# A change to a kernel

A Trainium2 kernel in Tile for eight cores. Each change is traced through the code before it is run; then its result is given, and at the end why.

## The inputs

From the reference program:

~~~python
kernel_name = 'mk_seq_postln_d1_jaxref_r8_5f2724'
_drawn_inputs = setup_float32
def setup_float32(seed: int=0):
    np.random.seed(seed)
    _w = jnp.asarray
    def _L0_attn_setup():
        import jax, jax.numpy as jnp
        import numpy as np
        D_MODEL = 128
        N_HEADS = 16
        HEAD_DIM = D_MODEL // N_HEADS
        key = jax.random.key(0)
        ks = jax.random.split(key, 5)
        x = jax.random.normal(ks[0], (2, 256, D_MODEL), dtype=jnp.float32)
        s_in = 1.0 / np.sqrt(D_MODEL)
        qkv_w = jax.random.uniform(ks[1], (3 * D_MODEL, D_MODEL), jnp.float32, -s_in, s_in)
        qkv_b = jax.random.uniform(ks[2], (3 * D_MODEL,), jnp.float32, -s_in, s_in)
        out_w = jax.random.uniform(ks[3], (D_MODEL, D_MODEL), jnp.float32, -s_in, s_in)
        out_b = jax.random.uniform(ks[4], (D_MODEL,), jnp.float32, -s_in, s_in)
        return {'x': x, 'qkv_w': qkv_w, 'qkv_b': qkv_b, 'out_w': out_w, 'out_b': out_b}
    _L0_attn_in = _L0_attn_setup()
    def _L0_ffn_setup():
        import jax, jax.numpy as jnp
        import numpy as np
        E = 8
        TOPK = 2
        def _moe_forward(x, Wg, W1, W2, W3):
            B, S, D = x.shape
            xt = x.reshape(-1, D)
            T = xt.shape[0]
            logits = xt @ Wg.T
            scores = jax.nn.softmax(logits, axis=-1)
            w, idx = jax.lax.top_k(scores, TOPK)
            w = w / (w.sum(axis=-1, keepdims=True) + 1e-20)
            cw = jnp.zeros((T, E), xt.dtype).at[jnp.arange(T)[:, None], idx].add(w)
            h = jax.nn.silu(jnp.einsum('td,ehd->teh', xt, W1)) * jnp.einsum('td,ehd->teh', xt, W3)
            out = jnp.einsum('teh,edh->ted', h, W2)
            y = jnp.einsum('te,ted->td', cw, out)
            return y.reshape(B, S, D)
        key = jax.random.key(0)
        k0, k1, k2, k3, k4 = jax.random.split(key, 5)
        B, S, D, H = (1, 256, 128, 352)
        scale = 0.02
        x = jax.random.normal(k0, (B, S, D), jnp.float32)
        Wg = jax.random.normal(k1, (E, D), jnp.float32) * scale
        W1 = jax.random.normal(k2, (E, H, D), jnp.float32) * scale
        W2 = jax.random.normal(k3, (E, D, H), jnp.float32) * scale
        W3 = jax.random.normal(k4, (E, H, D), jnp.float32) * scale
        return {'x': x, 'Wg': Wg, 'W1': W1, 'W2': W2, 'W3': W3}
    _L0_ffn_in = _L0_ffn_setup()
    _d = {'L0_attn_x': _L0_attn_in['x'], 'L0_attn_qkv_w': _L0_attn_in['qkv_w'], 'L0_attn_qkv_b': _L0_attn_in['qkv_b'], 'L0_attn_out_w': _L0_attn_in['out_w'], 'L0_attn_out_b': _L0_attn_in['out_b'], 'L0_ffn_Wg': _L0_ffn_in['Wg'], 'L0_ffn_W1': _L0_ffn_in['W1'], 'L0_ffn_W2': _L0_ffn_in['W2'], 'L0_ffn_W3': _L0_ffn_in['W3']}
    _x0 = _d['L0_attn_x']
    _d['L0_attn_x'] = jax.random.normal(jax.random.fold_in(jax.random.key(0), 1), (32, 256, 128), dtype=_x0.dtype)
    del _x0
    return _d
def setup_float32(seed=0):
    import zlib
    import numpy as np
    out = dict(_drawn_inputs(seed))
    spreads = {}
    factors = {'L0_ffn_Wg': 8.0, 'L0_ffn_W1': 8.0, 'L0_ffn_W2': 8.0, 'L0_ffn_W3': 8.0}
    for name, (base, spread) in spreads.items():
        noise = np.random.default_rng([zlib.crc32(name.encode()), seed]).standard_normal(out[name].shape)
        drawn = base * np.exp(spread * noise) if base else spread * noise
        out[name] = jnp.asarray(drawn.astype(out[name].dtype))
    for name, factor in factors.items():
        out[name] = (out[name] * factor).astype(out[name].dtype)
    return out
def setup_inputs():
    return {k: jnp.asarray(v).astype(jnp.bfloat16) for k, v in setup_float32(0).items()}
~~~

## The kernel

This version passes the check below. Parts that the changes do not touch are left out, as marked.

~~~python
import numpy as np
import ml_dtypes
import concourse.bass as bass
from concourse import mybir
from contextlib import ExitStack
F32 = mybir.dt.float32
BF = mybir.dt.bfloat16
I32 = mybir.dt.int32
U32 = mybir.dt.uint32
ACT = mybir.ActivationFunctionType
ALU = mybir.AluOpType
AX = mybir.AxisListType
ET = mybir.EngineType
NB = 4
S = 256
T_ = NB * S
D = 128
H = 16
E = 8
HID = 352
NF = 3 * E
NU = NF // 2
SCALE = 1.0 / float(np.sqrt(8.0))
SAFE = 60.0
NS = 5
EPS = 1e-5
def input_shard_spec():
    return {"L0_attn_x": (("core_a", "core_b", "hbm"), None, None)}
def _consts():
    p = np.arange(128)
    cf = np.zeros((128, 48), np.float32)
    for j in range(4):
        cf[:, j] = (p % 32) // 8 == j
# ... lines 34 to 47 left out
def kernel(tc, ins, outs):
    nc = tc.nc
    with ExitStack() as es:
        _body(tc, nc, es, ins, outs[0])
def _body(tc, nc, es, ins, out):
# ... lines 53 to 57 left out
    sb = es.enter_context(tc.tile_pool(name="sb", bufs=1))
    wk = es.enter_context(tc.tile_pool(name="wk", bufs=2))
    psm = es.enter_context(tc.tile_pool(name="psm", bufs=1, space=bass.MemoryType.PSUM))
    psa_cm = tc.tile_pool(name="psa", bufs=2, space=bass.MemoryType.PSUM)
    psa = psa_cm.__enter__()
    def big():
        return psa.tile([128, 2, 512], F32, name="big", tag="big", bufs=2)
    turn = [0, 0, True]
    def slot(tag, i, shape, dt):
        turn[i] += 1
        if turn[2] and turn[i] % 2 == 0:
            return psa.tile(shape, dt, name=tag + "b", tag=tag + "b", bufs=1)
        return psm.tile(shape, dt, name=tag, tag=tag, bufs=1)
    def misc(shape, dt=F32):
        return slot("misc", 0, shape, dt)
    def acc(shape):
        return slot("acc", 1, shape, F32)
    kept = {}
    def pt(name, b, shape, dt):
        if (name, b) not in kept:
            kept[name, b] = sb.tile(shape, dt, name="%s%d" % (name, b))
        return kept[name, b]
    xT = sb.tile([128, T_], BF, name="xT")
    qkvT = sb.tile([128, 3, 128], BF, name="qkvT")
    cb = sb.tile([128, 640], BF, name="cb")
    cf = sb.tile([128, 48], F32, name="cf")
    bqkv = sb.tile([128, 3], BF, name="bqkv")
    wo = sb.tile([128, 128], BF, name="wo")
    wg = sb.tile([8, 128], BF, name="wg")
    bo = sb.tile([128, 1], BF, name="bo")
    w1t = sb.tile([128, E * HID + 32], BF, name="w1t")
    w3t = sb.tile([128, E * HID + 32], BF, name="w3t")
    w2n = sb.tile([128, E, 384], BF, name="w2n")
    w2t = sb.tile([128, NF, 128], BF, name="w2t")
    neg = sb.tile([128, 128], F32, name="neg")
    nc.sync.dma_start_transpose(xT[:, None, :], x)
    nc.sync.dma_start_transpose(qkvT[:].rearrange("p c q -> p (c q)")[:, None, :], ins["L0_attn_qkv_w"][:, :])
    nc.scalar.dma_start(out=cb[:], in_=cb_d[:, :])
    nc.gpsimd.dma_start(out=cf[:], in_=cf_d[:, :])
    nc.gpsimd.dma_start(out=bqkv[:], in_=ins["L0_attn_qkv_b"][:].rearrange("(c p) -> p c", p=128))
    nc.sync.dma_start(out=wo[:], in_=ins["L0_attn_out_w"][:, :])
    nc.sync.dma_start(out=wg[:], in_=ins["L0_ffn_Wg"][:, :])
    nc.sync.dma_start(out=bo[:], in_=ins["L0_attn_out_b"][:].rearrange("(p c) -> p c", c=1))
    nc.sync.dma_start_transpose(w1t[:, None, 0:E * HID], ins["L0_ffn_W1"][:, :, :].flatten_outer_dims())
    nc.sync.dma_start_transpose(w3t[:, None, 0:E * HID], ins["L0_ffn_W3"][:, :, :].flatten_outer_dims())
    nc.gpsimd.memset(w2n[:, :, HID:384], 0.0)
    nc.gpsimd.memset(w1t[:, E * HID:E * HID + 32], 0.0)
    nc.gpsimd.memset(w3t[:, E * HID:E * HID + 32], 0.0)
    nc.sync.dma_start(out=w2n[:, :, 0:HID], in_=ins["L0_ffn_W2"][:, :, :].rearrange("e d h -> d e h"))
    nc.sync.dma_start(out=neg[:], in_=neg_d[:, :])
    nc.sync.dma_start_transpose(w2t[:], w2n[:].rearrange("d e h -> d (e h)"))
    ident = cb[:, 0:128]
    QK = sb.tile([128, NB, 2, S], BF, name="QK")
    Qp = sb.tile([128, 4, T_], BF, name="Qp")
    SQ = sb.tile([128, NB, 2, S], BF, name="SQ")
    CG = sb.tile([128, 144], BF, name="CG")
    WO2 = sb.tile([128, 144], BF, name="WO2")
    WOS = sb.tile([128, 2, 144], BF, name="WOS")
    brow = sb.tile([1, 144], BF, name="brow")
    flag = sb.tile([1, 1], I32, name="flag")
    warm = sb.tile([1, 8], F32, name="warm")
    dummy = sb.tile([128, 512], BF, name="dummy")
    ones1 = sb.tile([1, 128], BF, name="ones1")
    VV = sb.tile([128, 4 * NB, 8, 32], BF, name="VV")
    mask = sb.tile([128, 64], BF, name="mask")
    nmask = sb.tile([128, 64], BF, name="nmask")
    jm = sb.tile([128, 4], BF, name="jm")
    hsum = sb.tile([128, 32], BF, name="hsum")
    identf = sb.tile([128, 128], F32, name="identf")
    mhalf = sb.tile([128, 2, 1], F32, name="mhalf")
    def setup():
        nc.vector.memset(warm[:], 0.0)
        nc.scalar.activation(warm[:], warm[:], ACT.Exp)
        nc.vector.memset(dummy[:], 0.0)
        nc.vector.memset(ones1[:], 1.0)
        nc.vector.memset(mhalf[:], -0.5)
        nc.gpsimd.memset(mask[:], 3e38)
        nc.gpsimd.memset(nmask[:], 0.0)
        for hf in (slice(0, 64), slice(64, 128)):
            nc.gpsimd.affine_select(out=nmask[hf, :], in_=nmask[hf, :], pattern=[[1, 64]], base=0, channel_multiplier=-1, compare_op=ALU.is_ge, fill=-3e38)
            nc.gpsimd.affine_select(out=mask[hf, :], in_=mask[hf, :], pattern=[[1, 64]], base=0, channel_multiplier=-1, compare_op=ALU.is_ge, fill=0.0)
        nc.vector.memset(VV[:, 0:4], 0.0)
        nc.vector.memset(VV[0:64, 0:4, :, 8:9], 1.0)
        nc.vector.memset(VV[64:128, 0:4, :, 24:25], 1.0)
        nc.gpsimd.memset(VV[:, 4:16], 0.0)
        nc.gpsimd.memset(VV[0:64, 4:16, :, 8:9], 1.0)
        nc.gpsimd.memset(VV[64:128, 4:16, :, 24:25], 1.0)
        fill(8)
    def fill(n):
        wps = misc([128, 512])
        for i in range(n):
            nc.tensor.matmul(wps[:], lhsT=dummy[:, 0:128], rhs=dummy[:], start=True, stop=True)
    def setup2():
        nc.gpsimd.tensor_copy(out=jm[:], in_=cf[:, 0:4])
        nc.gpsimd.memset(hsum[:], 0.0)
        nc.gpsimd.tensor_copy(out=hsum[:, 0:16], in_=cf[:, 16:32])
        nc.gpsimd.tensor_copy(out=identf[:], in_=ident)
    held = {}
    def qk_pe(b, split=False):
        pq = None if split else misc([128, 2, S])
        if not split:
            held["qk", b] = pq
        for w in range(2):
            o = misc([128, S])[:] if split else pq[:, w, :]
            if split:
                held["qk", b, w] = o
            nc.tensor.matmul(o, lhsT=qkvT[:, w, :], rhs=xT[:, b * S:b * S + S], start=True, stop=True)
    def qk_cp(b, w, act=False):
        pq = held.pop(("qk", b, w))
        if act:
            nc.scalar.activation(QK[:, b, w, :], pq, ACT.Identity, bias=bqkv[:, w:w + 1])
        else:
            nc.vector.tensor_scalar(out=QK[:, b, w, :], in0=pq, scalar1=bqkv[:, w:w + 1], scalar2=None, op0=ALU.add)
    def qk_cps(b, eng):
        pq = held.pop(("qk", b))
        if eng == "A":
            for w in range(2):
                nc.scalar.activation(QK[:, b, w, :], pq[:, w, :], ACT.Identity, bias=bqkv[:, w:w + 1])
        else:
            nc.vector.tensor_tensor(out=QK[:, b], in0=pq[:], in1=bqkv[:, 0:2, None].to_broadcast([128, 2, S]), op=ALU.add)
    def pad(b, js, eng):
        cs = slice(b * S, b * S + S)
        for j in js:
            if eng == "G":
                nc.gpsimd.tensor_tensor(out=Qp[:, j, cs], in0=QK[:, b, 0, :], in1=jm[:, j:j + 1].to_broadcast([128, S]), op=ALU.mult)
            else:
                nc.vector.tensor_scalar(out=Qp[:, j, cs], in0=QK[:, b, 0, :], scalar1=cf[:, j:j + 1], scalar2=None, op0=ALU.mult)
    def prep_v(b):
        pv = held["v", b] = misc([128, 4, 64])
        wv = qkvT[:, 2, :].rearrange("c (g a j d) -> c a j g d", g=2, a=2, j=4)
        for k in range(4):
            c0 = b * S + 64 * k
            for a in range(2):
                nc.tensor.matmul(pv[64 * a:64 * a + 64, k, :], lhsT=xT[:, c0:c0 + 64], rhs=wv[:, a], start=True, stop=True)
    def prep_vcp(b):
        pv = held.pop(("v", b))
        for a in range(2):
            nc.vector.tensor_copy(out=VV[64 * a:64 * a + 64, 4 * b:4 * b + 4, :, 16 * a:16 * a + 8],
                                  in_=pv[64 * a:64 * a + 64, :, :].rearrange("p k (h d) -> p k h d", d=8))
    wgT = sb.tile([128, 8], BF, name="wgT")
    def small_w():
        nc.vector.tensor_copy(out=CG[:, 0:128], in_=cb[:, 128:256])
    def small_w0():
        pw = held["w"] = misc([128, 8], BF)
        nc.tensor.transpose(pw[:], wg[:], cb[0:8, 0:8])
    def small_w0c():
        nc.vector.tensor_copy(out=wgT[:], in_=held.pop("w")[:])
    def small_w1():
        pg = held["w"] = misc([128, 8])
        nc.tensor.matmul(pg[:], lhsT=cb[:, 128:256], rhs=wgT[:], start=True, stop=True)
    def small_w1c():
        pg = held.pop("w")
        nc.vector.tensor_copy(out=CG[:, 128:136], in_=pg[:])
        nc.vector.tensor_tensor(out=CG[:, 136:144], in0=pg[:], in1=CG[:, 128:136], op=ALU.subtract)
    def small_w2():
        pwo = held["w"] = misc([128, 144])
        nc.tensor.matmul(pwo[:], lhsT=wo[:], rhs=CG[:], start=True, stop=True)
    def small_w2c():
        g2 = sb.tile([128, 144], F32, name="g2")
        nc.vector.tensor_copy(out=g2[:], in_=held.pop("w")[:])
        nc.vector.tensor_copy(out=WO2[:, 0:128], in_=g2[:, 0:128])
        nc.vector.tensor_tensor(out=g2[:, 128:136], in0=g2[:, 128:136], in1=g2[:, 136:144], op=ALU.add)
        nc.vector.tensor_copy(out=WO2[:, 128:136], in_=g2[:, 128:136])
        nc.vector.tensor_tensor(out=WO2[:, 136:144], in0=g2[:, 128:136], in1=WO2[:, 128:136], op=ALU.subtract)
    def small_w3():
        pb = held["w"] = misc([1, 144])
        nc.tensor.matmul(pb[:], lhsT=bo[:], rhs=CG[:], start=True, stop=False)
        nc.tensor.matmul(pb[:], lhsT=bqkv[:, 2:3], rhs=WO2[:], start=False, stop=True)
    def small_w3c():
        nc.vector.tensor_copy(out=brow[:], in_=held.pop("w")[:])
    def small_w4():
        ps = held["w"] = misc([128, 2, 144])
        for i in range(2):
            nc.tensor.matmul(ps[:, i, :], lhsT=cb[:, 384 + 128 * i:512 + 128 * i], rhs=WO2[:], start=True, stop=True)
    def small_w4c():
        nc.vector.tensor_copy(out=WOS[:], in_=held.pop("w")[:])
    def bound1(b):
        nc.gpsimd.tensor_tensor(out=SQ[:, b], in0=QK[:, b], in1=QK[:, b], op=ALU.mult)
    nmax = sb.tile([128, 1], F32, name="nmax")
    bmax = sb.tile([1, 1], F32, name="bmax")
    def bound2():
        pn = held["n"] = misc([128, 512])
        for b in range(NB):
            nc.tensor.matmul(pn[32 * b:32 * b + 32, :], lhsT=hsum[:], rhs=SQ[:, b].rearrange("p w q -> p (w q)"), start=True, stop=True)
    def bound2c():
        nc.vector.tensor_reduce(out=nmax[:], in_=held.pop("n")[:], axis=AX.X, op=ALU.max)
    def bound3():
        pbd = held["n"] = misc([1, 128])
        nc.tensor.matmul(pbd[:], lhsT=nmax[:], rhs=identf[:], start=True, stop=True)
    def bound3c():
        nc.vector.tensor_reduce(out=bmax[:], in_=held.pop("n")[:], axis=AX.X, op=ALU.max)
        nc.vector.tensor_scalar(out=flag[:], in0=bmax[:], scalar1=SAFE / SCALE, scalar2=None, op0=ALU.is_le)
    def g_s(k, Kp=None):
        b, r = k // NS, k % NS
        Sp = big()
        def mm(o, g, j, kt, start):
            rg = slice(32 * g, 32 * g + 32)
            k0 = b * S + 64 * kt
            lhsT = QK[rg, b, 1, 64 * kt:64 * kt + 64] if Kp is None else Kp[rg, j, k0:k0 + 64]
            nc.tensor.matmul(o, lhsT=lhsT, rhs=Qp[rg, j, k0:(b + 1) * S], start=start, stop=True, skip_group_check=True)
# ... lines 258 to 271 left out
    def g_exp(k, Sp):
        P = Ps[k] = wk.tile([128, 2, 512], BF, name="P", tag="P", bufs=5)
        nc.scalar.activation(P[:].rearrange("p i q -> p (i q)"), Sp[:].rearrange("p i q -> p (i q)"), ACT.Exp, scale=SCALE)
    def g_mask(k):
        if k % NS == 4:
            v = Ps[k][:].rearrange("p i (j q) -> p (i j) q", j=4)[:, :, 0:64]
            nc.vector.tensor_tensor(out=v, in0=v, in1=mask[:, None, :].to_broadcast([128, 8, 64]), op=ALU.min)
    def g_av(k):
# ... lines 280 to 284 left out
        O = Os[b]
        def mm(j, i, q0, kt, rhs, start=False):
            c = 2 * (j % 2) + i
            nc.tensor.matmul(O[32 * c:32 * c + 32, j // 2, q0:256], lhsT=VV[:, 4 * b + kt, 2 * j + i, :], rhs=rhs, start=start, stop=True, skip_group_check=True)
# ... lines 289 to 298 left out
    def copy(eng, out, in_):
        if eng == "A":
            nc.scalar.copy(out=out, in_=in_)
        else:
            nc.vector.tensor_copy(out=out, in_=in_)
    ENG = {"D": nc.vector, "G": nc.gpsimd}
    def f_n1(b, eng):
        copy(eng, pt("OU", b, [128, 2, 256], BF)[:], Os[b][:])
    def f_n2(b):
        Dn = held["d", b] = misc([128, 2, 2, 8])
        for t in range(2):
            for i in range(2):
                nc.tensor.matmul(Dn[:, t, i, :], lhsT=pt("OU", b, [128, 2, 256], BF)[:, i, 128 * t:128 * t + 128], rhs=cb[:, 256:264], start=True, stop=True)
    def f_n3(b):
        nc.vector.reciprocal(out=pt("rec", b, [128, 2, 2, 8], F32)[:], in_=held.pop(("d", b))[:])
    def f_n4(b, eng):
        rec = pt("rec", b, [128, 2, 2, 8], F32)
        ENG[eng].tensor_copy(out=pt("rx", b, [128, 2, 2, 128], BF)[:].rearrange("p t i (c d) -> p (t i c) d", d=16),
                        in_=rec[:].rearrange("p t i (c o) -> p (t i c) o", o=1).to_broadcast([128, 32, 16]))
    def f_n5(b):
        D2 = held["d2", b] = misc([128, 2, 256])
        for i in range(2):
            for t in range(2):
                nc.tensor.matmul(D2[:, i, 128 * t:128 * t + 128], lhsT=pt("rx", b, [128, 2, 2, 128], BF)[:, t, i, :], rhs=ident, start=True, stop=True)
    def f_n6(b):
        nc.vector.tensor_tensor(out=pt("OT", b, [128, 2, 256], BF)[:], in0=pt("OU", b, [128, 2, 256], BF)[:], in1=held.pop(("d2", b))[:], op=ALU.mult)
    def f_r(b):
        OT = pt("OT", b, [128, 2, 256], BF)
        R = held["r", b] = misc([128, 2, 144])
        for t in range(2):
            q0 = b * S + t * 128
            for i in range(2):
                nc.tensor.matmul(R[:, t, :], lhsT=OT[:, i, 128 * t:128 * t + 128], rhs=WOS[:, i, :], start=(i == 0), stop=False)
            nc.tensor.matmul(R[:, t, :], lhsT=xT[:, q0:q0 + 128], rhs=CG[:], start=False, stop=False)
            nc.tensor.matmul(R[:, t, :], lhsT=ones1[:], rhs=brow[:], start=False, stop=True)
    def f_rcp(b, eng):
        copy(eng, pt("RS", b, [128, 2, 144], F32)[:], held.pop(("r", b))[:])
    def ln_ops(srcs, mv, rstd):
        st = [wk.tile([128, 6], F32, name="st", tag="st", bufs=8) for t in range(2)]
        ve = wk.tile([128, 2, 1], F32, name="ve", tag="ve", bufs=4)
        def stats():
            for t in range(2):
                nc.vector.bn_stats(out=st[t][:], in_=srcs[t])
        def aggr():
            for t in range(2):
                nc.vector.bn_aggr(out=mv[:, t, :], in_=st[t][:])
        def plus():
            nc.vector.tensor_scalar(out=ve[:], in0=mv[:, :, 1:2], scalar1=EPS, scalar2=None, op0=ALU.add)
        def power():
            nc.gpsimd.tensor_tensor(out=rstd[:], in0=ve[:], in1=mhalf[:], op=ALU.pow)
        return stats, aggr, plus, power
    def f_x1(b):
        RS = pt("RS", b, [128, 2, 144], F32)
        mv, rstd = pt("mv", b, [128, 2, 2], F32), pt("rstd", b, [128, 2, 1], F32)
        x1 = pt("x1", b, [128, 2, 128], BF)
        for t in range(2):
            nc.vector.tensor_scalar(out=x1[:, t, :], in0=RS[:, t, 0:128], scalar1=mv[:, t, 0:1], scalar2=rstd[:, t, :], op0=ALU.subtract, op1=ALU.mult)
    def f_x1t(b):
        px = held["x1t", b] = misc([128, 2, 128], BF)
        for t in range(2):
            nc.tensor.transpose(px[:, t, :], pt("x1", b, [128, 2, 128], BF)[:, t, :], ident)
    def f_x1tcp(b, eng):
        copy(eng, pt("x1T", b, [128, 256], BF)[:], held.pop(("x1t", b))[:].rearrange("p t q -> p (t q)"))
    def f_gate(b):
        RS, rstd = pt("RS", b, [128, 2, 144], F32), pt("rstd", b, [128, 2, 1], F32)
        L, m8, top, rest, mk, ex, sm, s2 = (pt(n, b, [128, 2, w], F32) for n, w in
                                            (("L", 8), ("m8", 8), ("top", 8), ("rest", 8), ("mk", 8), ("ex", 8), ("sm", 1), ("s2", 1)))
        v = nc.vector
        def first():
            v.memset(top[:], 3e38)
            v.tensor_tensor(out=L[:], in0=RS[:, :, 128:136], in1=RS[:, :, 136:144], op=ALU.add)
        def top8():
            for t in range(2):
                v.max(out=m8[:, t, :], in_=L[:, t, :])
        def top2():
            v.tensor_copy(out=top[:, :, 0:2], in_=m8[:, :, 0:2])
        def drop():
            for t in range(2):
                v.match_replace(out=rest[:, t, :], in_to_replace=top[:, t, :], in_values=L[:, t, :], imm_value=-3e38)
        def pick1():
            v.tensor_tensor(out=mk[:], in0=rest[:], in1=L[:], op=ALU.not_equal)
        def pick2():
            for t in range(2):
                v.tensor_scalar(out=L[:, t, :], in0=L[:, t, :], scalar1=m8[:, t, 0:1], scalar2=rstd[:, t, :], op0=ALU.subtract, op1=ALU.mult)
        def expo():
            nc.scalar.activation(ex[:], L[:], ACT.Tanh, scale=0.5)
        def frac1():
            v.tensor_scalar(out=L[:], in0=ex[:], scalar1=-1.0, scalar2=1.0, op0=ALU.mult, op1=ALU.add)
        def frac2():
            v.reciprocal(out=L[:], in_=L[:])
        def frac3():
            v.scalar_tensor_tensor(out=ex[:], in0=ex[:], scalar=1.0, in1=L[:], op0=ALU.add, op1=ALU.mult)
        def sums():
            v.tensor_reduce(out=sm[:], in_=ex[:], axis=AX.X, op=ALU.add)
        def keep():
            v.tensor_tensor(out=ex[:], in0=ex[:], in1=mk[:], op=ALU.mult)
        def total():
            v.tensor_reduce(out=s2[:], in_=ex[:], axis=AX.X, op=ALU.add)
        def eps():
            v.scalar_tensor_tensor(out=s2[:], in0=sm[:], scalar=1e-20, in1=s2[:], op0=ALU.mult, op1=ALU.add)
        def inv():
            v.reciprocal(out=s2[:], in_=s2[:])
        def out():
            v.tensor_tensor(out=pt("cw", b, [128, 2, 8], BF)[:], in0=ex[:], in1=s2[:].to_broadcast([128, 2, 8]), op=ALU.mult)
        return first, top8, top2, drop, pick1, pick2, expo, (frac1, frac2, frac3), sums, keep, total, eps, inv, out
    cwds = [nc.dram_tensor("cwd%d" % b, [16, 128], BF) for b in range(NB)]
    def f_cwt(b):
        pc = held["cwt", b] = misc([16, 128], BF)
        nc.tensor.transpose(pc[:], pt("cw", b, [128, 2, 8], BF)[:].rearrange("p t e -> p (t e)"), ident)
    def f_cwtcp(b):
        cwT = pt("cwT", b, [16, 128], BF)
        nc.vector.tensor_copy(out=cwT[:], in_=held.pop(("cwt", b))[:])
        nc.sync.dma_start(out=cwds[b][:, :], in_=cwT[:])
        CW = pt("CW", b, [128, 2, 8, 128], BF)
        nc.sync.dma_start(out=CW[:], in_=cwds[b][:, :].rearrange("(o t e) q -> o t e q", o=1, t=2).to_broadcast([128, 2, 8, 128]))
    def f_xe(b, e0, ne, eng):
        xe, CW, x1T = pt("xe", b, [128, 2, 8, 128], BF), pt("CW", b, [128, 2, 8, 128], BF), pt("x1T", b, [128, 256], BF)
        ENG[eng].tensor_tensor(out=xe[:, :, e0:e0 + ne], in0=CW[:, :, e0:e0 + ne],
                          in1=x1T[:].rearrange("p (t o q) -> p t o q", t=2, o=1).to_broadcast([128, 2, ne, 128]), op=ALU.mult)
    clk = dict(P=0.0, A=0.0, D=0.0, G=0.0)
    T = {}
    rel = []
    replay = []
    active = []
    recording = [True]
    def at(eng, deps):
        return max([T[d][0] + (0.13 if T[d][1] == eng else 0.2) for d in deps] + [0.0])
    def put(eng, cost, key, f, deps=(), frees=None):
        if frees:
            deps = list(deps) + (rel[-2:-1] if turn[2] else rel[-1:])
            rel.append(frees)
        clk[eng] = max(clk[eng], at(eng, deps)) + cost
        T[key] = (clk[eng], eng)
        f()
    def blocked(e):
        if any(d not in T for d in e["deps"]):
            return True
        return bool(e["frees"]) and any(k not in T for k in (rel[:-1] if turn[2] else rel))
    def emit(ch, eng):
        e = ch[1].pop(0)
        f = (lambda: e["f"](eng)) if e["pick"] else e["f"]
        if ch[2] and recording[0]:
            replay.append(f)
        put(eng, e["engs"][eng], e["key"], f, e["deps"], e["frees"])
        if e["key"][0] == "cc":
            T["CW", e["key"][1]] = (T[e["key"]][0] + 5.0, "")
    def choose(e):
        if e["key"][0] == "HF" and "A" in e["engs"]:
            if any(c[2] for c in active):
                via = max(clk["G"], max(clk["A"], at("A", e["deps"])) + 0.678) + 1.107
                return "D" if via > clk["P"] + 3.0 or clk["A"] > clk["P"] + 0.8 else "A"
            direct = max(clk["D"], at("D", e["deps"])) + 0.6
            via = max(clk["G"], max(clk["A"], at("A", e["deps"])) + 0.678) + 1.107 + 2 * max(0.0, clk["A"] - clk["P"] - 0.8)
            return "D" if direct <= via else "A"
        return min(e["engs"], key=lambda g: max(clk[g], at(g, e["deps"])) + e["engs"][g])
    def advance(now, lim=0.0, ahead=0.8):
        again = True
        while again:
            again = False
            for ch in list(active):
                while ch[1]:
                    e = ch[1][0]
                    if blocked(e):
                        break
                    eng = choose(e)
                    r, cost = at(eng, e["deps"] + ((rel[-2:-1] if turn[2] else rel[-1:]) if e["frees"] else [])), e["engs"][eng]
                    if eng == "P" or eng == "A" and not mphase[0]:
                        if r > clk[eng] + 0.05 and r + cost > lim:
                            break
                    elif r > max(clk[eng], now) + (0.16 if eng == "D" else 1.0):
                        break
                    if clk[eng] > now + (ahead if eng in "DP" else 4.0):
                        break
                    emit(ch, eng)
                    again = True
                if not ch[1]:
                    active.remove(ch)
    def force(*keys):
        for key in keys:
            while key not in T:
                ch = [c for c in active if any(e["key"] == key for e in c[1])][0]
                e = ch[1][0]
                if blocked(e):
                    force(*[d for d in e["deps"] if d not in T])
                    if e["frees"]:
                        force(*[k for k in (rel[:-1] if turn[2] else rel) if k not in T])
                else:
                    emit(ch, choose(e))
        active[:] = [c for c in active if c[1]]
    def launch(items, record=False, front=False):
        ch = ["", [dict(pick=isinstance(g, dict), engs=g if isinstance(g, dict) else {g: c}, key=k, f=f, deps=list(d), frees=fr) for g, c, k, f, d, fr in items], record]
        active.insert(len(active) if front is False else int(front) - 1, ch)
    def prep_chain(b):
        b_ = lambda f, *a: (lambda *e: f(b, *a, *e))
        launch([("P", 0.26, ("qk", b), b_(qk_pe), [], ("QK", b)),
                (dict(A=0.6, D=0.62), None, ("QK", b), b_(qk_cps), [("qk", b)], None),
                ("D", 0.4, ("pad0", b), lambda: pad(b, (0, 1), "D"), [("QK", b)], None),
                (dict(D=0.2, G=0.56), None, ("pad2", b), lambda e: pad(b, (2,), e), [("QK", b)], None),
                (dict(D=0.2, G=0.56), None, ("pad3", b), lambda e: pad(b, (3,), e), [("QK", b)], None),
                ])
    def values(b):
        launch([("P", 0.35, ("v", b), lambda: prep_v(b), [], ("VV", b)), ("D", 0.68, ("VV", b), lambda: prep_vcp(b), [("v", b)], None)])
    def weights():
        launch([("D", 0.1, "w", small_w, [], None),
                ("P", 0.05, "w0", small_w0, [], "w0c"), ("D", 0.1, "w0c", small_w0c, ["w0"], None),
                ("P", 0.05, "w1", small_w1, ["w0c"], "w1c"), ("D", 0.25, "w1c", small_w1c, ["w1"], None),
                ("P", 0.15, "w2", small_w2, ["w1c"], "w2c"), ("D", 0.9, "w2c", small_w2c, ["w2"], None),
                ("P", 0.2, "w3", small_w3, ["w2c"], "w3c"), ("D", 0.25, "w3c", small_w3c, ["w3"], None),
                ("P", 0.25, "w4", small_w4, ["w2c"], "w4c"), ("D", 0.4, "w4c", small_w4c, ["w4"], None)])
    def bounds():
        launch([("G", 1.11, ("sq", b), (lambda b=b: bound1(b)), [("QK", b)], None) for b in range(NB)] +
               [("P", 0.9, "b2", bound2, [("sq", b) for b in range(NB)], "b2c"), ("D", 0.65, "b2c", bound2c, ["b2"], None),
                ("P", 0.1, "b3", bound3, ["b2c"], "flag"), ("D", 0.5, "flag", bound3c, ["b3"], None)], front=2)
    def chain(b):
        K = lambda n: (n, b)
        b_ = lambda f, *a: (lambda *e: f(b, *a, *e))
        RS, mv, rstd = pt("RS", b, [128, 2, 144], F32), pt("mv", b, [128, 2, 2], F32), pt("rstd", b, [128, 2, 1], F32)
        stats, aggr, plus, power = ln_ops([RS[:, t, 0:128] for t in range(2)], mv, rstd)
        first, top8, top2, drop, pick1, pick2, expo, frac, sums, keep, total, eps, inv, out = f_gate(b)
        cp = dict(A=0.4, D=0.4) if mphase[0] else dict(D=0.4)
        launch([("P", 0.16, K("n2"), b_(f_n2), [K("OU")], K("n3")),
                ("D", 0.27, K("n3"), b_(f_n3), [K("n2")], None),
                (dict(D=0.35, G=1.1), None, K("n4"), b_(f_n4), [K("n3")], None),
                ("P", 0.3, K("n5"), b_(f_n5), [K("n4")], K("n6")),
                ("D", 0.61, K("n6"), b_(f_n6), [K("n5")], None),
                ("P", 0.35, K("r"), b_(f_r), [K("n6"), "w3c", "w4c"], K("rcp")),
                (cp, None, K("rcp"), b_(f_rcp), [K("r")], None),
                ("D", 0.41, K("st"), stats, [K("rcp")], None),
                ("D", 0.16, K("ag"), aggr, [K("st")], None),
                ("D", 0.11, K("L"), first, [K("rcp")], None),
                ("D", 0.07, K("pl"), plus, [K("ag")], None),
                ("D", 0.16, K("m8"), top8, [K("L")], None),
                ("G", 0.67, K("pw"), power, [K("pl")], None),
                ("D", 0.07, K("t2"), top2, [K("m8")], None),
                ("D", 0.16, K("dr"), drop, [K("t2")], None),
                ("D", 0.09, K("p1"), pick1, [K("dr")], None),
                ("D", 0.39, K("p2"), pick2, [K("pw"), K("p1")], None),
                ("A", 0.11, K("ex"), expo, [K("p2")], None),
                ("D", 0.51, K("x1"), b_(f_x1), [K("pw")], None),
                ("P", 0.11, K("xt"), b_(f_x1t), [K("x1")], K("x1T")),
                ("D", 0.09, K("f1"), frac[0], [K("ex")], None),
                (dict(A=0.27, D=0.27), None, K("x1T"), b_(f_x1tcp), [K("xt")], None),
                ("D", 0.1, K("f2"), frac[1], [K("f1")], None),
                ("D", 0.09, K("f3"), frac[2], [K("f2")], None),
                ("D", 0.09, K("sm"), sums, [K("f3")], None),
                ("D", 0.09, K("kp"), keep, [K("f3")], None),
                ("D", 0.09, K("s2"), total, [K("kp")], None),
                ("D", 0.07, K("ep"), eps, [K("s2"), K("sm")], None),
                ("D", 0.08, K("iv"), inv, [K("ep")], None),
                ("D", 0.09, K("cw"), out, [K("iv")], None),
                ("P", 0.06, K("ct"), b_(f_cwt), [K("cw")], K("cc")),
                ("D", 0.13, K("cc"), b_(f_cwtcp), [K("ct")], None)], record=True, front=b == 0)
        launch([(dict(D=0.34, G=1.11), None, ("xe", b, i), b_(f_xe, 2 * i, 2), [("CW", b), K("x1T")], None) for i in range(4)], record=True)
    hTs, Ys = {}, {}
    def block(k):
        return k // 3 * HID + k % 3 * 128
    sls = {}
    def m_h1(n, hh):
        b, u = n // NU, n % NU
        x1T = kept["x1T", b]
        HA = hh.tile([128, 512], F32, name="HA", tag="HA", bufs=3)
        sl = sls[n] = wk.tile([128, 512], BF, name="sl", tag="sl", bufs=4)
        for s in range(2):
            f0 = block(2 * u + s)
            nc.tensor.matmul(HA[:, s * 256:s * 256 + 256], lhsT=w1t[:, f0:f0 + 128], rhs=x1T[:], start=True, stop=True)
        launch([("A", 0.478, ("sl", n), lambda: nc.scalar.activation(sl[:], HA[:], ACT.Silu), [("H1", n)], None)])
    def m_h3(n, hh):
        b, u = n // NU, n % NU
        xe, sl = kept["xe", b], sls.pop(n)
        HB = hh.tile([128, 512], F32, name="HB", tag="HB", bufs=3)
        for s in range(2):
            f0 = block(2 * u + s)
            nc.tensor.matmul(HB[:, s * 256:s * 256 + 256], lhsT=w3t[:, f0:f0 + 128], rhs=xe[:, :, (2 * u + s) // 3, :], start=True, stop=True)
        hT = hTs[n] = wk.tile([128, 2, 256], BF, name="hT", tag="hT", bufs=10)
        h = hT[:].rearrange("p s q -> p (s q)")
        def gate(eng):
            if eng == "D":
                nc.vector.tensor_tensor(out=h, in0=HB[:], in1=sl[:], op=ALU.mult)
                T["hT", n] = T["HF", n]
            else:
                h3 = wk.tile([128, 512], BF, name="h3", tag="h3", bufs=3)
                nc.scalar.copy(out=h3[:], in_=HB[:])
                put("G", 1.107, ("hT", n), lambda: nc.gpsimd.tensor_tensor(out=h, in0=h3[:], in1=sl[:], op=ALU.mult), [("HF", n)])
        launch([(dict(D=0.602) if n >= NU * NB - 2 else dict(D=0.602, A=0.478), None, ("HF", n), gate, [("sl", n), ("H", n)], None)])
    def m_y(n):
        b, u = n // NU, n % NU
        if u == 0:
            Ys[b] = acc([128, 2, 128])
            for t in range(2):
                nc.tensor.matmul(Ys[b][:, t, :], lhsT=kept["x1T", b][:, t::2], rhs=ident, start=(t == 0), stop=False, skip_group_check=True)
        for s in range(2):
            k = 2 * u + s
            for t in range(2):
                nc.tensor.matmul(Ys[b][:, t, :], lhsT=hTs[n][0:96 if k % 3 == 2 else 128, s, t::2], rhs=w2t[0:96 if k % 3 == 2 else 128, k, :], start=False, stop=(k == NF - 1 and t == 1), skip_group_check=True)
    everys = [sb.tile([128, 8, 256], BF, name="every%d" % b) for b in range(NB)]
    def fin(b, cc):
        K = lambda n: (n, b)
        Y = Ys[b]
        mv, rstd = pt("mv2", b, [128, 2, 2], F32), pt("rstd2", b, [128, 2, 1], F32)
        y = pt("y", b, [128, 2, 128], BF)
        last = b == NB - 1
        src = Y if last else pt("YS", b, [128, 2, 128], F32)
        if not last:
            put("A", 0.35, K("YS"), lambda: nc.scalar.copy(out=src[:], in_=Y[:]), [("Y", b)])
        else:
            T[K("YS")] = T["Y", b]
        stats, aggr, plus, power = ln_ops([src[:, t, :] for t in range(2)], mv, rstd)
        def root():
            nc.scalar.activation(rstd[:], mv[:, :, 1:2], ACT.Sqrt, bias=cf[:, 8:9])
        def inverse():
            nc.vector.reciprocal(out=rstd[:], in_=rstd[:])
        def norm():
            for t in range(2):
                nc.vector.tensor_scalar(out=y[:, t, :], in0=src[:, t, :], scalar1=mv[:, t, 0:1], scalar2=rstd[:, t, :], op0=ALU.subtract, op1=ALU.mult)
        def send():
            cc.remote_dma_broadcast_einops(everys[b][:], y[:].rearrange("p t d -> p (t d)"), remote_sem=cc.sems[b], repeat="R p f -> S p R f")
            T["recv", b] = (clk["G"] + (0.0 if last else 4.0), "")
        def get():
            cc.wait_inc(cc.sems[b], 16, acquire=[everys[b][:]])
            store(b)
        if last:
            launch([("D", 0.41, K("st2"), stats, [K("YS")], None), ("D", 0.16, K("ag2"), aggr, [K("st2")], None), ("A", 0.15, K("sq2"), root, [K("ag2")], None),
                    ("D", 0.1, K("in2"), inverse, [K("sq2")], None), ("D", 0.64, K("no"), norm, [K("in2")], None), ("G", 0.1, K("send"), send, [K("no")], None),
                    ("G", 0.05, K("got"), get, [("recv", b)], None)], front=True)
            return
        launch([("D", 0.41, K("st2"), stats, [K("YS")], None), ("D", 0.16, K("ag2"), aggr, [K("st2")], None), ("D", 0.07, K("pl2"), plus, [K("ag2")], None),
                ("G", 0.67, K("pw2"), power, [K("pl2")], None), ("D", 0.52, K("no"), norm, [K("pw2")], None), ("G", 0.1, K("send"), send, [K("no")], None),
                ("G", 0.05, K("got"), get, [("recv", b)], None)], front=True)
    def store(b):
        nc.sync.dma_start(out=out[:, :, :].rearrange("(r b) (p t) d -> b p r (t d)", b=NB, t=2)[b], in_=everys[b][:])
    NG = NS * NB
    mphase = [False]
    with tc.manual_schedule(engines={ET.PE, ET.Activation, ET.Pool, ET.DVE, ET.SP}):
# ... lines 632 to 653 left out
        for k in range(NG + 2):
            now = clk["P"]
            if k < NG:
# ... lines 657 to 664 left out
                if k % NS == 4:
                    launch([("D", 0.335, ("P", k), lambda k=k: g_mask(k), [("e", k)], None)], front=True)
                else:
                    T["P", k] = T["e", k]
# ... lines 669 to 684 left out
            if k == 8:
                bounds()
            advance(clk["P"])
        force(("cc", 0), *[("OU", b) for b in range(NB)])
        while any(q not in T for q in rel):
            force(*[q for q in rel if q not in T][:1])
        recording[0] = False
        with tc.If(rv < 1):
            with tc.tile_pool(name="tm", bufs=2) as tm:
                Kp = tm.tile([128, 4, T_], BF, name="Kp", bufs=1)
# ... lines 695 to 705 left out
                    f()
        psa_cm.__exit__(None, None, None)
        turn[2] = False
        mphase[0] = True
        hh = es.enter_context(tc.tile_pool(name="psh", bufs=3, space=bass.MemoryType.PSUM, reuse_waits="tile"))
        after = max(clk.values()) + 4.0
        for g in clk:
            clk[g] = after
        clk["A"] += 1.3 - 4.0
        ydone, n, n1 = 0, 0, 0
        nsteps = NU * NB
        with tc.collective(replica_groups=[list(range(8))], shared_outs=[e[:] for e in everys], sems=NB) as cc:
            while ydone < nsteps:
                for b, first in ((2, 0), (3, 10)):
                    if n1 >= first and ("launched", b) not in T:
                        T["launched", b] = (0.0, "")
                        chain(b)
                when = {}
                if n1 < nsteps and n1 - n < 3:
                    when["H1", n1] = [("x1T", n1 // NU)] + ([("sl", n1 - 3)] if n1 >= 3 else [])
                if n < n1 and n - ydone < 9:
                    when["H", n] = [("sl", n), ("xe", n // NU, ((2 * n + 1) % NF) // 6)][1:] + ([("HF", n - 3)] if n >= 3 else [])
                if ydone < n:
                    when["Y", ydone] = [("hT", ydone)] + ([("YS", ydone // NU - 1)] if ydone % NU == 0 and ydone else [])
                ready = sorted((max(clk["P"] + 0.02, at("P", d)), ("H", "H1", "Y").index(k[0]) if n >= nsteps - 10 else ("Y", "H", "H1").index(k[0]), k) for k, d in when.items() if all(q in T for q in d))
                go = ready[0][0] if ready else clk["P"] + 0.3
                if go > clk["P"] + 0.05:
                    before = sum(len(c[1]) for c in active)
                    advance(go, go)
                    if sum(len(c[1]) for c in active) != before:
                        continue
                if not ready:
                    clk["P"] += 0.1
                    continue
                kind, i = ready[0][2]
                if kind == "Y":
                    put("P", 0.264, ("y", i), lambda: m_y(i), when["Y", i])
                    ydone += 1
                    if ydone % NU == 0:
                        T["Y", ydone // NU - 1] = (clk["P"], "P")
                        fin(ydone // NU - 1, cc)
                    if n == nsteps and ("root", 0) not in T and ("HF", n - 1) in T:
                        put("A", 1.4, ("root", 0), lambda: nc.scalar.activation(warm[:], warm[:], ACT.Sqrt))
                elif kind == "H1":
                    put("P", 0.262, ("H1", i), lambda: None, when["H1", i])
                    m_h1(i, hh)
                    n1 += 1
                else:
                    put("P", 0.262, ("H", i), lambda: None, when["H", i])
                    m_h3(i, hh)
                    n += 1
                advance(clk["P"])
            while active:
                force(active[0][1][-1]["key"])
def _true_max(nc, tm, big, misc, Qp, Kp, neg, ident):
    for b in range(NB):
        for t in range(2):
            q0 = b * S + t * 128
            n = 128 * (t + 1)
            mp = tm.tile([128, 4, 128], BF, name="mp")
            nc.vector.memset(mp[:], 0.0)
            for j in range(4):
                for gg in range(2):
# ... lines 769 to 772 left out
                    ms = tm.tile([128, 2, 256], F32, name="ms")
# ... lines 774 to 776 left out
                    mx = tm.tile([128, 2, 1], F32, name="mx")
                    nc.vector.tensor_reduce(out=mx[:], in_=ms[:, :, 0:n], axis=AX.X, op=ALU.max)
                    for i in range(2):
                        r = 32 * (gg * 2 + i) + 8 * ((j + 1) % 4)
# ... lines 781 to 786 left out
~~~

## The check

Each version is built for the chip and then run in the instruction-level simulator with its race detector on. The run must end, and the outputs must be finite and agree with the reference within bounds. A version can fail by a data race, a semaphore race, a deadlock, NaN or inf, wrong values, a read of memory that it has not written, or a refusal by the build. The simulator fills memory that was never written with NaN and refuses most reads of bytes that still belong to an earlier tile. Tile gives a tile its slot at its first write; tiles of one tag take their slots in the order in which the code first writes them, while other ready work may be reordered; a deadlock over slots is found when the kernel is built.

## Change 1, to the kernel above

~~~diff
--- before.py
+++ after.py
@@ -417,6 +417,7 @@
                           in1=x1T[:].rearrange("p (t o q) -> p t o q", t=2, o=1).to_broadcast([128, 2, ne, 128]), op=ALU.mult)
     clk = dict(P=0.0, A=0.0, D=0.0, G=0.0)
     T = {}
+    cold = [0.0]
     rel = []
     replay = []
     active = []
@@ -427,7 +428,8 @@
         if frees:
             deps = list(deps) + (rel[-2:-1] if turn[2] else rel[-1:])
             rel.append(frees)
-        clk[eng] = max(clk[eng], at(eng, deps)) + cost
+        begin = max(clk[eng], at(eng, deps))
+        clk[eng] = begin + (cost * 1.63 if eng == "P" and begin < cold[0] else cost)
         T[key] = (clk[eng], eng)
         f()
     def blocked(e):
@@ -712,6 +714,7 @@
         for g in clk:
             clk[g] = after
         clk["A"] += 1.3 - 4.0
+        cold[0] = after + 8.0
         ydone, n, n1 = 0, 0, 0
         nsteps = NU * NB
         with tc.collective(replica_groups=[list(range(8))], shared_outs=[e[:] for e in everys], sems=NB) as cc:
~~~

### Trace

1. The hunks in order.
   - Hunk 1 adds `cold = [0.0]`, a Python list beside `T` and `rel`. No tile, bank, semaphore or tag.
   - Hunk 2 splits the clock update in `put` into `begin` and a cost scaled by 1.63 when `eng == "P" and begin < cold[0]`. It touches only the Python floats in `clk` and `T`.
   - Hunk 3 sets `cold[0] = after + 8.0` after the clocks are reset, before the MoE loop.

   The emitted instructions keep their operands. What can change is the trace order of the last phase, and the engine choice where `choose` compares clocks.

2. Is `cold` in scope and defined before its first read? It is created in `_body` before `put` is defined, and `put` only reads `cold[0]`. The assignment in hunk 3 is an item assignment, in `_body` itself. Nothing printed rebinds `cold`. Closed.

3. Does the attention phase change? Until hunk 3, `cold[0]` is 0.0. `clk["P"]` starts at 0.0 and `at` returns at least 0.0, so `begin >= 0.0` and `begin < 0.0` is false. The sum equals the old one. `recording[0]`, `replay` and the `tc.If` body are therefore identical, provided the omitted lines 632 to 653 do not lower a clock below zero; those lines are unseen.

4. In the MoE loop, `clk["P"] = after`. The first `H1` has cost 0.262, and now 0.262 * 1.63 = 0.427. Later PE starts below `after + 8.0` are dearer; `Y` becomes 0.430. After that the old cost returns. So about 18 or so PE steps are spaced wider, and D, A and G work is admitted earlier relative to PE.

5. Can the new order break the PSUM slots of `HA` (bufs 3)? `H1` at n1 requires `("sl", n1 - 3)` in `T`, through `all(q in T for q in d)`. `T` gets that key when the Silu reading the old `HA` is emitted. So at n1 = 3, `sl 0` has been traced before `HA 3` is written. `HB` likewise asks `("HF", n - 3)`, set by `put` just before `gate` runs inside the same call. Membership does not depend on times. Closed by these two conditions.

6. SBUF rotation. `sl` has bufs 4 and `n1 - n < 3` at launch: at n1 = 4, n is at least 2. The last reader of `sl` 0 is `gate` of `HF 0`; is it traced before the Silu of n1 = 4 is? `H1 4` needs only `sl 1`, and its Silu then enters `active`. With n = 2, `HF 0` may still wait in `active`, as `HF` demands only its own deps. If Silu 4 were emitted first, its slot wait would point at a read of `sl 0` that comes later in the trace.

7. Testing step 6: `HF 0` has deps `sl 0` and `H 0`, both present once n is 1, so it is unblocked at the front of its own chain. A delay comes only from the clock tests in `advance`. These two chains are walked in launch order in `active`, and `HF 0` was launched at n = 0, before Silu 4. On A, Silu 4 needs `clk["A"] <= now + 4.0`; on D, `HF` needs `clk["D"] <= now + 0.8`. So a busy DVE can hold `HF 0` back while A proceeds. The bound is `HF (n - 3)`: with n = 2 it is not yet demanded. The race is one of pace; slower PE lets D and A drain more between PE steps, which moves away from it. `choose` can still favour D during the chains, but A is admitted too when `clk["A"] <= clk["P"] + 0.8` and `via <= clk["P"] + 3.0`. Dearer PE costs shrink `clk["A"] - clk["P"]`, so this relaxes as well.

8. `hT` has bufs 10 and `n - ydone < 9`: at n = 10, ydone is at least 2, so `hT 0` has been read by `m_y(0)`. `h3` with 3 is written and read inside one `gate` call. `acc` with `turn[2]` False is one slot; `Y` at the next batch requires `("YS", b - 1)`. None of these is a clock test.

9. Misc PSUM in this phase is one slot: `blocked` demands every key of `rel`, so a new misc tile waits for its predecessor's reader to be traced. Unaffected by time.

10. Can the loop fail to end? If nothing is ready, `clk["P"] += 0.1`, which bypasses `put`, then the loop repeats; `go > clk["P"] + 0.05` makes `advance(go, go)` run with growing time. Each blocked item eventually passes its clock tests. The 1.63 factor adds a finite amount. `advance`'s estimate for P uses the unscaled cost in `r + cost > lim`, a heuristic only. An order that differs still keeps dependencies because callers check `q in T`.

11. Values: `HF` on either engine computes the same product, with one extra bf16 rounding of `HB` through `h3`, already used in the passing version. `sends` through `cc.sems[b]` keep their own semaphore per batch; the `recv` offsets are unchanged. `fin` is called in batch order, from the ydone count.

12. Weighing. The change is a cost-model refinement with no new access. The riskiest access is the write of `sl` slot 0 by Silu 4 against `gate` 0's read; it closes only by pace, via the walk `for ch in list(active)` in launch order and a slower PE that gives the other engines more room. The remaining slots close by membership in `T`. The forecast is a pass, with a slot deadlock as the small residual.

Verdict before the run: it passes the check (chance of passing: 88 in 100).

### Result

The version deadlocked.

~~~text
concourse.bass_interp.DeadlockException: Deadlock detected!
Tile sl_2775 (needed by I-2778, InstActivation from kernel.py::566) is waiting for a slot of tag 'sl' (without tag= or offset=, a tile's tag is its name) of pool 'wk' (bufs=4); all of that tag's slots are held by sl_2705, sl_2721, sl_2734, sl_2743.
Tile HB_2803 (needed by I-2804, InstMatmult from kernel.py::573) is waiting for a slot of tag 'HB' (without tag= or offset=, a tile's tag is its name) of pool 'psh' (bufs=3); all of that tag's slots are held by HB_2713, HB_2727, HB_2764.
If the tiles on a line above must be live at the same time, raise bufs= for their tag or give some of them another tag.
Core 0, ins I-2785, InstTensorCopy from kernel.py::582 deadlocked waiting for instruction I-2778, InstActivation from kernel.py::566 to start in instruction I-2785
Core 0, ins I-2786, InstTensorTensor from kernel.py::583 deadlocked waiting for instruction I-2785, InstTensorCopy from kernel.py::582 to complete in instruction I-2786
Core 0, ins I-2787, InstTensorTensor from kernel.py::578 deadlocked waiting for instruction I-2786, InstTensorTensor from kernel.py::583 to start in instruction I-2787
Core 0, ins I-2792, InstActivation from kernel.py::566 deadlocked waiting for instruction I-2785, InstTensorCopy from kernel.py::582 to start in instruction I-2792
Core 0, ins I-2792, InstActivation from kernel.py::566 deadlocked waiting for instruction I-2778, InstActivation from kernel.py::566 to start in instruction I-2792
Core 0, ins I-2793, InstTensorScalarPtr from kernel.py::614 deadlocked waiting for instruction I-2787, InstTensorTensor from kernel.py::578 to start in instruction I-2793
Core 0, ins I-2794, InstTensorScalarPtr from kernel.py::614 deadlocked waiting for instruction I-2793, InstTensorScalarPtr from kernel.py::614 to start in instruction I-2794
[cut]
~~~

## Trying a fix

Step 6 names it. I-2778 is the Silu wanting a fifth `sl` slot beside `sl_2705` to `sl_2743`; ScalarE's gate copy I-2785, which must free one, is traced behind it. `H1` must demand `("HF", n1 - 4)`, keeping bufs=4.

~~~diff
--- before.py
+++ after.py
@@ -726,5 +726,5 @@
                 when = {}
                 if n1 < nsteps and n1 - n < 3:
-                    when["H1", n1] = [("x1T", n1 // NU)] + ([("sl", n1 - 3)] if n1 >= 3 else [])
+                    when["H1", n1] = [("x1T", n1 // NU)] + ([("sl", n1 - 3)] if n1 >= 3 else []) + ([("HF", n1 - 4)] if n1 >= 4 else [])
                 if n < n1 and n - ydone < 9:
                     when["H", n] = [("sl", n), ("xe", n // NU, ((2 * n + 1) % NF) // 6)][1:] + ([("HF", n - 3)] if n >= 3 else [])
~~~

With `HF n1 - 4` in `T`, the gate reading that `sl` is traced before Silu `n1` is launched, so at most four are live. `n1 - n < 3` means the gate is already launched, so the loop cannot starve. `HB_2803` should then follow, since its own membership test holds. The added wait moves the order again, a small residual risk. Chance of passing: 88 in 100.

The patched version passed the check.

The run confirms that `("HF", n1 - 4)` in the `H1` guard cures the fault; the patched version was not run on a chip. One phrase is off: "copy I-2785, which must free one". That copy reads only `HB`; the multiply behind it reads `sl`. The scaled cost stays; what goes is tracing `H1` ahead of that gate. The same demand in the Silu's `launch` deps would hold back less, untested. `st` and `ve` were not examined.

## Why change 1 failed

Deciding rule, from the code: before Silu m is emitted, the gate of m-4 must be, unless that gate can never come to wait, by queue order or by data, for Silu m. A gate copy on ScalarE behind Silu m does. `n1 - n < 3` ensures that H m-3 was issued, and `("HF", n - 3)` then forces only HF m-6. The version before the change had the same guards and was protected only by its pacing.

On a chip. The build stops while the instructions are being ordered, so no program exists and nothing reaches a chip.

The trace in hindsight. Step 6 named the missing order: "Silu 4 were emitted first, its slot wait would point at a read of `sl 0` that comes later". Step 7 dismissed it with "slower PE lets D and A drain more", without running a clock.

Two printed lines opposed that. In `advance`, the `break` after a failed clock test leaves only the inner `while ch[1]`, so a held HF does not stop the later Silu's chain; launch order alone does not close the slot. In `choose`, while a recorded chain is active, `"D" if via > clk["P"] + 3.0 or clk["A"] > clk["P"] + 0.8 else "A"` favours "A" as `clk["P"]` grows. That can put the copy on the queue which the waiting Silu blocks, so "this relaxes as well" pointed the wrong way.

Steps 5 and 8 demanded a guard line for `HA`, `HB` and `hT`. Held to the same standard, `sl` had none for m-4, as step 7 itself recorded with "it is not yet demanded"; the patched version adds it. Step 7 also took `sl 0` as present once n is 1, but the `[1:]` in `when["H", n]` drops `("sl", n)`, so H 0 does not demand it; `H1 3` does. Step 12 accepted pace as a closure. Its "The remaining slots close by membership in `T`" also went beyond the steps, since none of them examined `st` or `ve`.

To carry over. When a change touches a cost model that decides emission order, check for each rotating tag whether the issue guards force every use of the tile `bufs` places earlier to be emitted before the new write. If they do not, and such a use can come to wait, by queue order or by data, for the waiting writer, timing alone does not close the slot.
